# A change to a kernel

A Trainium2 kernel in raw Bass. Each change is traced through the code before it is run; then its result is given, and at the end why.

## The inputs

From the reference program:

~~~python
kernel_name = 'mk_adaln_ffn_d4_seqx_r4_1634b2'
~~~

The reference program's inputs, by name, type and shape:

~~~text
x: float32 [2, 1024, 256]
cond_8: float32 [2, 8]
L0_cond_W_up: float32 [8, 512, 256]
L0_cond_b_up: float32 [8, 512]
L0_cond_W_gate: float32 [8, 512, 256]
L0_cond_b_gate: float32 [8, 512]
L0_cond_W_down: float32 [8, 256, 512]
L0_cond_b_down: float32 [8, 256]
L0_ffn_w_q: float32 [2048, 256]
L0_ffn_keys: float32 [8, 64, 2, 128]
L0_ffn_expert_down: float32 [4096, 256]
L0_ffn_expert_up: float32 [4096, 256]
L0_ffn_norm_w: float32 [256]
L1_cond_W_base: float32 [256, 256]
L1_cond_b_base: float32 [256]
L1_cond_As: float32 [8, 16, 256]
L1_cond_Bs: float32 [8, 256, 16]
L1_ffn_base_W: float32 [256, 256]
L1_ffn_base_b: float32 [256]
L1_ffn_shared_A: float32 [16, 256]
L1_ffn_shared_B: float32 [256, 16]
L1_ffn_routed_A: float32 [6, 16, 256]
L1_ffn_routed_B: float32 [6, 256, 16]
L1_ffn_router_W: float32 [6, 256]
L1_ffn_router_b: float32 [6]
L2_cond_skill_gate: float32 [8, 256, 1024]
L2_cond_skill_up: float32 [8, 256, 1024]
L2_cond_skill_down: float32 [8, 1024, 256]
L2_cond_shared_gate: float32 [256, 1024]
L2_cond_shared_up: float32 [256, 1024]
L2_cond_shared_down: float32 [1024, 256]
L2_ffn_w_gate: float32 [768, 256]
L2_ffn_w_up: float32 [768, 256]
L2_ffn_w_down: float32 [256, 768]
L3_cond_weight: float32 [8, 256, 256]
L3_cond_mask: float32 [256, 256]
L3_cond_bias: float32 [256]
L3_ffn_in_proj_w: float32 [768, 256]
L3_ffn_in_proj_b: float32 [768]
L3_ffn_out_proj_w: float32 [256, 256]
L3_ffn_out_proj_b: float32 [256]
L3_ffn_ln1_g: float32 [256]
L3_ffn_ln1_b: float32 [256]
L3_ffn_ln2_g: float32 [256]
L3_ffn_ln2_b: float32 [256]
L3_ffn_wg: float32 [256, 8]
L3_ffn_w1: float32 [8, 256, 1024]
L3_ffn_b1: float32 [8, 1024]
L3_ffn_w2: float32 [8, 1024, 256]
L3_ffn_b2: float32 [8, 256]
~~~

## The kernel

This version passes the check below. Parts that the changes do not touch are left out, as marked.

~~~python
import itertools
from contextlib import ExitStack
import concourse.bass as bass
from concourse import mybir
F32 = mybir.dt.float32
U32 = mybir.dt.uint32
ALU = mybir.AluOpType
ACT = mybir.ActivationFunctionType
AX_X = mybir.AxisListType.X
P = 128
B, S, D = 2, 1024, 256
T = B * S
# ... lines 13 to 49 left out
class Stage:
# ... lines 51 to 57 left out
    def sb(self, name, shape, dt=F32):
        return self.ctx.enter_context(self.nc.sbuf_tensor(f"{self.name}_{name}", shape, dt))
    def ps(self, name, shape):
        return self.ctx.enter_context(self.nc.psum_tensor(f"{self.name}_{name}", shape, F32))
    def sem(self, name):
        return self.ctx.enter_context(self.nc.semaphore(f"{self.name}_{name}"))
# ... lines 64 to 253 left out
            def mean(q):
                pe.wait_ge(sq_done, (q + 1) * C)
                if q > 0:
                    pe.wait_ge(ms_done, q)
                for c in range(C):
                    mm = pe.matmul(ps_v[:], g.mean_w[:], sq[:, c, :], start=(c == 0), stop=(c == C - 1))
                mm.then_inc(ms_ready, 1)
            def fold(r, part):
                if part == 0:
                    pe.wait_ge(copied, r)
                c = r // 2
                for k in range(part * per_round // 2, (part + 1) * per_round // 2):
                    n = (r % 2) * per_round + k
                    mm = pe.matmul(ps_f[:, k * NKEYS:(k + 1) * NKEYS], g.wq[:, n, c * P:(c + 1) * P], g.keys[:, n, :],
                                   start=(k == 0), stop=True, skip_group_check=True)
                if part == 1:
                    mm.then_inc(folded, 1)
            def left(q):
                b = q // BPB
                pe.wait_ge(out_load[b], 16)
                pe.wait_ge(hid_done, (q + 1) * M0)
                if q > 0:
                    pe.wait_ge(xc_done, q * C)
                for c in range(C):
                    for m in range(M0):
                        mm = pe.matmul(ps_d[:, c, :], w_down[b][:, m, c * P:(c + 1) * P], hid[:, m, :],
                                       start=(m == 0), stop=(m == M0 - 1))
                    mm.then_inc(down_ready, 1)
            pe.wait_ge(pair_ready, 1)
            pe.matmul(ps_f[:, 0:2 * B], ones_row[:], wpair[:], start=True, stop=True).then_inc(pair_spread, 1)
            pe.wait_ge(consts, 6)
            for q in range(NBLK):
                pe.wait_ge(xload[q], 16)
                if q % BPB == 0:
                    pe.wait_ge(in_load[q // BPB], 16)
                for m in range(M0):
                    entered(q, m)
                    if m == 1 and q > 0:
                        mean(q - 1)
                if q == 0:
                    pe.wait_ge(key_load, 32)
                    pe.wait_ge(pair_ready, 2)
                fold(q, 0)
                if q + 1 < NBLK:
                    fold(q, 1)
                left(q)
            fold(NBLK - 1, 1)
            mean(NBLK - 1)
            keep_running(pe, g, ps_u[0][:], 5)
        @block.scalar
        def _(act):
            act.wait_ge(d, 7)
            for b in range(B):
                e = slice(8 * b, 8 * b + 8)
                act.activation(ex[:, e], shifted[:, e], ACT.Exp, accum_out=total[:, b:b + 1]).then_inc(exp_done, 1)
            def deviation(q):
                act.wait_ge(ms_ready, q + 1)
                act.activation(ms[:], ps_v[:], ACT.Sqrt, bias=g.eps[:, 0:1]).then_inc(ms_done, 1)
            act.wait_ge(consts, 6)
            for q in range(NBLK):
                b = q // BPB
                act.wait_ge(out_load[b], 16)
                for m in range(M0):
                    n = q * M0 + m
                    act.wait_ge(up_ready, n + 1)
                    if q > 0:
                        act.wait_ge(hid_done, n - M0 + 1)
                    act.activation(su[:, m, :], ps_u[m % 2][:], ACT.Silu, bias=b_up[b][:, m:m + 1]).then_inc(su_done, 1)
                    if m == 1 and q > 0:
                        deviation(q - 1)
                if q > 0:
                    act.wait_ge(xn_done, q * C)
                for c in range(C):
                    act.wait_ge(down_ready, q * C + c + 1)
                    act.activation(xc[:, c, :], ps_d[:, c, :], ACT.Identity, bias=b_down[b][:, c:c + 1]).then_inc(xc_done, 1)
                    act.wait_ge(xc_done, q * C + c + 1)
                    act.activation(sq[:, c, :], xc[:, c, :], ACT.Square).then_inc(sq_done, 1)
            deviation(NBLK - 1)
GAT = NBLK - 1
GT = TPB
# ... lines 334 to 339 stand in the diff
def early_views(g):
    e = g.early
    return {
        "a_rows": e[:, 0:D], "b_rows": e[:, D:2 * D],
        "w_base": e[:, 2 * D:4 * D].rearrange("p (c d) -> p c d", c=C),
        "cat": e[:, 4 * D:4 * D + C * CAT].rearrange("p (c n) -> p c n", c=C),
        "rb": e[0:LOW, 1772:1772 + D], "cols": e[:, 2028:2028 + 2 * C], "w_rep": e[:, 2032:2032 + B], "rbias": e[:, 2034:2034 + E1],
    }
PB = 256
NPB = (T - BLK) // PB
PT = PB // P
PAIRS = 16
WJ = NJ
WC = 64
CHUNKS = PB // 2 // PAIRS
CPT = CHUNKS // PT
RING = 4
NGRP = NJ // 2
GPC = NGRP // CHUNKS
def peer(nc, a, g):
    with Stage(nc, "peer") as st:
        sb, ps, sem = st.sb, st.ps, st.sem
        down, up = g.down, g.up
        hg = [sb(f"hg{i}", [P, NJ, PB]) for i in range(2)]
        am = [g.early[:].rearrange("p (m n) -> p m n", m=PAIRS)] + [sb(f"am{i}", [P, PAIRS, P]) for i in range(1, RING)]
        bm = [g.route[:].rearrange("p (m j) -> p m j", m=PAIRS)] + [sb(f"bm{i}", [P, PAIRS, WJ]) for i in range(1, RING)]
        xin = sb("xin", [P, C, PB])
        xt = sb("xt", [P, C, PB])
        slots = [sb(f"slots{i}", [P, 3, PB // 2]) for i in range(2)]
        s8 = sb("s8", [P, NG, 8])
        i8 = sb("i8", [P, NG, 8], U32)
        i8f = sb("i8f", [P, NG, 8])
        sums = sb("sums", [P, HEADS, 8, 8])
        f8 = sb("f8", [P, SLOTS])
        p8 = sb("p8", [P, SLOTS], U32)
        rank = sb("rank", [P, 2, SLOTS], U32)
        rankf = sb("rankf", [P, 2, SLOTS])
        oneh = sums[:].rearrange("p h a b -> p (h a) b")
        ij = s8[:].rearrange("p (z g) k -> p z (g k)", z=2)
        ju = sb("ju", [P, SLOTS], U32)
        jb = sb("jb", [P, 2, SLOTS], U32)
        jf = sb("jf", [P, 2, SLOTS])
        codes = sb("codes", [P, 3, SLOTS])
        ps_h = [ps(f"ps_h{i}", [P, 2, PB]) for i in range(2)]
        ps_w = ps("ps_w", [P, 2, PAIRS, WJ])
        ps_o = ps("ps_o", [P, C, PB])
        ps_s = ps("ps_s", [P, 2, BLK])
        ps_t = ps("ps_t", [P, BLK])
        xload, early = sem("xload"), sem("early")
        xt_done, sim_ready, sim_read, vstep, seen = sem("xt_done"), sem("sim_ready"), sem("sim_read"), sem("vstep"), sem("seen")
        codes_done, turned, kept = sem("codes_done"), sem("turned"), sem("kept")
        h_ready, gelu_done = sem("h_ready"), sem("gelu_done")
        a_done, beq_done, b_done = sem("a_done"), sem("beq_done"), sem("b_done")
        w_begun, w_ready, p_done, o_ready, x_done = sem("w_begun"), sem("w_ready"), sem("p_done"), sem("o_ready"), sem("x_done")
        block = st.block()
        per_tile = NG + 1 + 2 * HEADS + 3 + 1 + 2 * 3 + 1 + 2 + 1 + 2
        @block.sync
        def _(sp):
            def load_x(i):
                sp.dma_start(xin[:], a["x"][:, :, bass.ds(i * PB, PB)]).then_inc(xload, 16)
            load_x(0)
            with sp.Fori(1, NPB - 1) as r:
                sp.wait_ge(x_done, r)
                load_x(r)
            sp.wait_ge(w_ready, NPB * CHUNKS)
            v = early_views(g)
            for name, buf in (("l1_a", v["a_rows"]), ("l1_b", v["b_rows"]), ("l1_w", v["w_rep"]), ("l1_wbase", v["w_base"]),
                              ("l1_cols", v["cols"]), ("l1_basew", v["cat"][:, :, 0:D]), ("l1_rw", v["cat"][:, :, D:D + E1]),
                              ("l1_ra", v["cat"][:, :, D + E1:CAT])):
                sp.dma_start(buf, a[name]).then_inc(early, 16)
            sp.dma_start(g.early[E1:LOW, 1772:1772 + D], a["l1_rb"]).then_inc(early, 16)
            sp.dma_start(v["rbias"], a["l1_rbias"].partition_broadcast(P)).then_inc(early, 16)
            sp.wait_ge(x_done, NPB - 1)
            load_x(NPB - 1)
            sp.wait_ge(early, 16 * 10)
        @block.tensor
        def _(pe):
            def scores(i, t):
                n = i * PT + t
                if t == 0:
# ... lines 420 to 634 left out
                    s.did(dve.scalar_tensor_tensor(out=jf[:, 0, :], in0=ij[:, 1, :], scalar=float(NKEYS), in1=ij[:, 0, :],
                                                   op0=ALU.mult, op1=ALU.add))
                    s.did(dve.tensor_scalar(g.wgt[:, t, :], f8[:], 0.0, None, ALU.max))
                    s.settle(dve)
                    s.did(dve.tensor_copy(g.eid[:, t, :], jf[:, 0, :]))
                    s.settle(dve)
                    dve.sem_inc(vstep, per_tile - s.n)
                    return
                s.did(dve.tensor_copy(ju[:], ij[:, 1, :]))
                s.settle(dve)
                s.did(dve.tensor_scalar(jb[:, 0, :], ju[:], 1, None, ALU.bitwise_and))
                s.did(dve.tensor_scalar(jb[:, 1, :], ju[:], 1, None, ALU.logical_shift_right))
                s.settle(dve)
                s.did(dve.tensor_copy(jf[:], jb[:]))
                s.settle(dve)
                dve.wait_ge(turned, n)
                s.did(dve.tensor_copy(codes[:, 1, :], jf[:, 1, :]))
                s.did(dve.tensor_scalar(codes[:, 2, :], f8[:], 0.0, None, ALU.max))
                dve.scalar_tensor_tensor(out=codes[:, 0, :], in0=jf[:, 0, :], scalar=64.0, in1=ij[:, 0, :],
                                         op0=ALU.mult, op1=ALU.add).then_inc(codes_done, 1)
                dve.wait_ge(codes_done, n + 1)
                assert s.n == per_tile, s.n
                yield
            def build(i, c, half):
                if c % CPT == 0:
                    dve.wait_ge(kept, (i * PT + c // CPT + 1) * 6)
                col = slice(c * PAIRS, (c + 1) * PAIRS)
                dve.tensor_tensor(bm[c % RING][:], g.iota_a[:, 0:WJ].unsqueeze(1).to_broadcast([P, PAIRS, WJ]),
                                  slots[half][:, 1, col].unsqueeze(2).to_broadcast([P, PAIRS, WJ]), ALU.is_equal).then_inc(beq_done, 1)
                dve.tensor_tensor(am[c % RING][:], g.iota_a[:].unsqueeze(1).to_broadcast([P, PAIRS, P]),
                                  slots[half][:, 0, col].unsqueeze(2).to_broadcast([P, PAIRS, P]), ALU.is_equal).then_inc(a_done, 1)
            def add_out(i):
                dve.wait_ge(xload, i * 16 + 16)
                dve.wait_ge(o_ready, i + 1)
                dve.tensor_tensor(g.x[:, :, bass.ds(i * PB, PB)], ps_o[:], xin[:], ALU.add).then_inc(x_done, 1)
            def work(i, half, first=False, last=False, route=True):
                for c in range(CHUNKS):
                    n = i * CHUNKS + c
                    at = c + RING - 1
                    if not (last and at >= CHUNKS):
                        dve.wait_ge(w_ready, n)
                        build(i + at // CHUNKS, at % CHUNKS, (half + at // CHUNKS) % 2)
                    if c == 0 and not first and not last:
                        add_out(i - 1)
                    if first:
                        if c % CPT == 0:
                            parts = pick(i + 1, c // CPT)
                        for _ in range(GPC):
                            next(parts)
                    if c == 0:
                        dve.wait_ge(gelu_done, i * NGRP + NGRP + 1)
                    dve.wait_ge(w_ready, n + 1)
                    t0 = c // CPT * P + c % CPT * PAIRS
                    h = hg[half][:].rearrange("p j (z m) -> p z j m", z=PT * 2)
                    z0, m0 = 2 * (c // CPT), c % CPT * PAIRS
                    acts = h[:, z0:z0 + 2, :, m0:m0 + PAIRS]
                    dve.tensor_tensor(acts, ps_w[:].rearrange("p z m j -> p z j m"), acts, ALU.mult).then_inc(p_done, 1)
                if route:
                    for t in range(PT):
                        for _ in pick(i + 2, t):
                            pass
            dve.sem_inc(p_done, 1)
            for t in range(PT):
                for _ in pick(0, t):
                    pass
            for c in range(RING - 1):
                build(0, c, 0)
            work(0, 0, first=True)
            with dve.Fori(0, NPB // 2 - 2) as r:
                work(r * 2 + 1, 1)
                work(r * 2 + 2, 0)
            work(NPB - 3, 1)
            work(NPB - 2, 0, route=False)
            work(NPB - 1, 1, last=True, route=False)
            add_out(NPB - 2)
            for t in range(2):
                for _ in pick(NPB, t, late=True):
                    pass
            add_out(NPB - 1)
            dve.wait_ge(x_done, NPB)
# ... lines 715 to 720 stand in the diff
def lora(nc, a, g):
    with Stage(nc, "lora") as st:
        sb, ps, sem = st.sb, st.ps, st.sem
        v = early_views(g)
        a_rows, b_rows, w_base, cat = v["a_rows"], v["b_rows"], v["w_base"], v["cat"]
        rb, cols, w_rep, rbias = v["rb"], v["cols"], v["w_rep"], v["rbias"]
        b_scaled = [sb(f"b_scaled{b}", [P, D]) for b in range(B)]
        lifted = [sb(f"lifted{b}", [P, C, D]) for b in range(B)]
        joined = [sb("joined0", [P, C, CAT]), g.joined]
        off = g.off
        n_blk, tiles = GAT, GAT * TPB
        logit = sb("logit", [P, tiles, E1])
        peak = sb("peak", [P, tiles])
        ex = sb("ex", [P, tiles, E1])
        gate = sb("gate", [P, tiles, 8])
        g8 = sb("g8", [P, tiles, 8])
        gi = sb("gi", [P, tiles, 8], U32)
        gif = sb("gif", [P, tiles, 8])
        hot = sb("hot", [P, 2, tiles, E1])
        sparse = sb("sparse", [P, tiles, E1])
        total = sb("total", [P, tiles])
        inv = sb("inv", [P, tiles])
        wide = sb("wide", [P, tiles, LOW])
        hs = sb("hs", [LOW, tiles * P])
        hw = [sb(f"hw{i}", [LOW, BLK]) for i in range(2)]
        ps_a = ps("ps_a", [P, C, BLK])
        ps_l = ps("ps_l", [P, tiles, 8])
        ps_h = ps("ps_h", [P, BLK])
        ps_o = [ps(f"ps_o{i}", [P, C, BLK]) for i in range(2)]
        presets, ahead = sem("presets"), sem("ahead")
        scaled, lift_ready, lift_done = sem("scaled"), sem("lift_ready"), sem("lift_done")
        off_done, join_ready, join_done = sem("off_done"), sem("join_ready"), sem("join_done")
        l_ready, ex_done, h_ready, hs_done, vstep = sem("l_ready"), sem("ex_done"), sem("h_ready"), sem("hs_done"), sem("vstep")
        wide_done, w_ready, hw_done, o_ready, x_done = sem("wide_done"), sem("w_ready"), sem("hw_done"), sem("o_ready"), sem("x_done")
        block = st.block()
        all_e = [P, tiles, E1]
        blocks = [slice(q * BLK, (q + 1) * BLK) for q in range(n_blk)]
        low_bank = [ps_h[:], ps_a[:, 0, :], ps_a[:, 1, :]]
        out_bank = [ps_o[0], ps_o[1], ps_a]
        @block.sync
        def _(sp):
            e = sp.value_load(g.pair_idx[0:1, 0:1], min_val=0, max_val=E8 - 1)
            sp.dma_start(g.skill[:], a["skills"][bass.ds(e, 1), :, :].rearrange("a p n -> p (a n)")).then_inc(ahead, 16)
            sp.wait_ge(ahead, 16)
        @block.gpsimd
        def _(pool):
            pool.memset(rb[0:E1, :], 0.0).then_inc(presets, 1)
            pool.memset(gate[:], -1.0).then_inc(presets, 1)
            pool.memset(wide[:], 1.0).then_inc(presets, 1)
            pool.wait_ge(presets, 3)
            for n in range(NRING - 1):
                if n > 0:
                    pool.wait_ge(hs_done, n_blk)
                fetch_rows(pool, g, (g.qw, g.held)[n][:, 0:RROWS * 2 * D].rearrange("p (k n) -> p k n", k=RROWS), n)
        @block.tensor
        def _(pe):
            def lift(b):
                pe.wait_ge(scaled, b + 1)
                for m in range(C):
                    pe.matmul(ps_o[b][:, m, 0:D], b_scaled[b][:, m * P:(m + 1) * P], a_rows, start=True, stop=False)
                    for c in range(C):
                        mm = pe.matmul(ps_o[b][:, m, c * P:(c + 1) * P], w_base[:, c, m * P:(m + 1) * P], g.ident[:],
                                       start=False, stop=(c == C - 1))
                mm.then_inc(lift_ready, 1)
            def offsets():
                for k, (i, n) in enumerate(((0, P), (P, P), (D, LOW))):
                    for m in range(C):
                        mm = pe.matmul(ps_h[0:n, k:k + 1], cat[:, m, i:i + n], cols[:, m:m + 1], start=(m == 0), stop=(m == C - 1))
                mm.then_inc(lift_ready, 1)
            def join(b):
                to = (ps_a, ps_o[0])[b]
                pe.wait_ge(lift_done, b + 1)
                for c in range(C):
                    for m in range(C):
                        mm = pe.matmul(to[:, c, 0:CAT], lifted[b][:, m, c * P:(c + 1) * P], cat[:, m, :], start=(m == 0), stop=(m == C - 1))
                mm.then_inc(join_ready, 1)
            def low(q):
                pe.wait_ge(join_done, max(q // BPB + 1, 1))
                if q == 0:
                    pe.wait_ge(off_done, 2)
# ... lines 801 to 938 left out
def skills(nc, a, g):
    with Stage(nc, "skills") as st:
# ... lines 941 to 970 left out
        dots = sb("dots", [P, 2, RROWS])
        acts = sb("acts", [P, 2, RROWS])
        wacts = sb("wacts", [P, 2, RROWS])
        at3 = slice(GAT * BLK, (GAT + 1) * BLK)
        rows = [t[:, 0:RROWS * 2 * D].rearrange("p (k n) -> p k n", k=RROWS) for t in (g.qw, g.held, g.ring2)]
        xt3 = [t[:, RROWS * 2 * D:RROWS * 2 * D + 2 * D] for t in (g.qw, g.held)]
# ... lines 977 to 1002 left out
        after = {}
# ... lines 1004 to 1006 left out
        after = {name: n for name, (n, _) in after.items()}
# ... lines 1008 to 1016 left out
        def _(dve):
# ... lines 1018 to 1085 left out
            def product(n):
                t = n // (SLOTS // RROWS)
                dve.wait_ge(g.row_load[n % NRING], 16 * RROWS * (n // NRING + 1))
                of = rows[n % NRING][:, :, 0:D]
# ... lines 1090 to 1092 left out
                for k in range(RROWS):
                    dve.scalar_tensor_tensor(out=of[:, k, :], in0=of[:, k, :], scalar=1.0, in1=x, op0=ALU.mult, op1=ALU.mult,
                                             accum_out=dots[:, n % 2, k:k + 1]).then_inc(mul_done, 1)
            def gather(n):
                t, k0 = n // (SLOTS // RROWS), n % (SLOTS // RROWS) * RROWS
                dve.wait_ge(act_done, n + 1)
                then(dve.tensor_tensor(wacts[:, n % 2, :], acts[:, n % 2, :], g.wgt[:, t, k0:k0 + RROWS], ALU.mult))
                for k in range(RROWS):
                    row, by, to = rows[n % NRING][:, k, D:2 * D], wacts[:, n % 2, k:k + 1], sum3[:, t, :]
# ... lines 1102 to 1180 left out
                marks["mixed"] = s.n
                dve.wait_ge(early, 16 * 5)
                for e in range(E3):
                    dve.wait_ge(w2_loads[e % 2], 16 * (e // 2 + 1))
                    for f in range(n_f):
                        by, to = b1[:, f * E3 + e:f * E3 + e + 1], g.part[:, e, :]
                        if f == 0:
                            s.did(dve.tensor_scalar(to, w2[e % 2][:, f, :], by, None, ALU.mult))
                        else:
                            s.did(dve.scalar_tensor_tensor(out=to, in0=w2[e % 2][:, f, :], scalar=by, in1=to, op0=ALU.mult, op1=ALU.add))
                        s.settle(dve)
                    marks["biased", e] = s.n
                    yield
            picks = itertools.chain(pick(2), pick(3))
            dve.wait_ge(block3_step, after["xt_kept"])
            for j in range(len(plan)):
                hidden(j)
                i = j // 2
                if j % 2 == 0 and i < NCH:
                    product(i)
                    next(picks, None)
                if j % 2 == 1 and i < NCH:
                    gather(i)
                if j == TURN3:
                    outcome()
                    chain = gates()
                if TURN3 + 2 <= j < TURN3 + 5:
                    next(chain)
                if j == TURN3 + 5:
                    weighted()
                if j == TURN3 + 6:
                    low_out()
                    rest = late()
                if j > TURN3 + 6:
                    next(rest, None)
                if j >= n_q + 3 and j % n_q == 3:
                    peaks(j // n_q - 1)
            for _ in rest:
                pass
            peaks(NBLK - 1)
            s.settle(dve)
        @block.sync
        def _(sp):
            for name, buf in (("l3_win", g.w_in), ("l3_bin", g.b_in), ("l3_bbot", g.b_bot)):
                sp.dma_start(buf[:], a[name]).then_inc(early, 16)
            def load_skill(b, s, begun):
                e = sp.value_load(g.pair_idx[0:1, b * 8 + s:b * 8 + s + 1], min_val=0, max_val=E8 - 1)
                for i, n in enumerate(begun):
                    at = slice(i * nw // PARTS, (i + 1) * nw // PARTS)
                    if n > 0:
                        sp.wait_ge(g_ready, n)
                    sp.dma_start(w[s][:, at], a["skills"][bass.ds(e, 1), :, at].rearrange("a p n -> p (a n)")).then_inc(wload[s], 16)
            load_skill(0, 1, [i // 2 for i in range(PARTS)])
            for i in range(PARTS):
                at = slice(i * nw // PARTS, (i + 1) * nw // PARTS)
                sp.wait_ge(g_ready, PARTS // 2 + i)
                sp.dma_start(w[2][:, at], a["skill_shared"][:, at]).then_inc(wload[2], 16)
            sp.dma_start(b1[:], a["l3_b1"]).then_inc(early, 16)
            sp.wait_ge(block3_step, after["xt_kept"])
            sp.wait_ge(sim_read, 2)
            sp.dma_start(g.x[:, :, at3], a["x"][:, :, at3]).then_inc(early, 16)
            for s in range(2):
                last = n_q + (s + 1) * M2
                sp.wait_ge(d_ready, last)
                load_skill(1, s, [last + 2 + i for i in range(PARTS)])
            sp.wait_ge(vstep, marks["used", NCH - 1])
            sp.dma_start(g.held[:], a["q_w"]).then_inc(late_load, 16)
            for name, buf in (("l3_w", ws), ("l3_mask", mask)):
                sp.dma_start(buf[:], a[name]).then_inc(late_load, 16)
            for e in range(E3):
                sp.wait_ge(vstep, marks["mixed"] if e < 2 else marks["biased", e - 2])
                sp.dma_start(w2[e % 2][:], a["l3_w2"][e]).then_inc(w2_loads[e % 2], 16)
            sp.wait_ge(early, 16 * 5)
        @block.gpsimd
        def _(pool):
            for t in (gate3[:], wide3):
                pool.memset(t, -1.0 if t is not wide3 else 1.0).then_inc(presets, 1)
            for n in range(NRING - 1, NCH):
                t, k0 = n // (SLOTS // RROWS), n % (SLOTS // RROWS) * RROWS
                if t >= 2 and k0 == 0:
# ... lines 1261 to 1268 stand in the diff
            pool.partition_all_reduce(warm[:, 1:2], warm[:, 0:1], P, bass.bass_isa.ReduceOp.max).then_inc(presets, 1)
            pool.wait_ge(presets, 4)
        @block.tensor
        def _(pe):
            def scores(t):
                if t == 2:
                    pe.wait_ge(block3_step, after["xt_kept"])
                else:
                    pe.wait_ge(sim_read, t - 2)
                for h in range(2):
                    for c in range(C):
                        mm = pe.matmul(spare[h][:], g.x[:, c, GAT * BLK + t * P:GAT * BLK + (t + 1) * P],
                                       g.key_map[:, c, h * BLK:(h + 1) * BLK], start=(c == 0), stop=(c == C - 1))
                mm.then_inc(sim_ready, 1)
            def down(j):
                q, s, m = plan[j]
                pe.wait_ge(hid_done, j + 1)
                if j % n_q == 0 and q > 0:
                    pe.wait_ge(y_done, q * C)
                for c in range(C):
                    mm = pe.matmul(acc[c][:], w_down[s][:, m, c * P:(c + 1) * P], hid[j % 4][:],
                                   start=(s == 0 and m == 0), stop=(s == 2 and m == M2 - 1))
                mm.then_inc(d_ready, 1)
            for c in range(C):
                for t in range(GT):
                    i = t * C + c
                    mm = pe.transpose(spare[t // 2][:, (t % 2) * D + c * P:(t % 2) * D + (c + 1) * P],
                                      g.x[:, c, GAT * BLK + t * P:GAT * BLK + (t + 1) * P], g.ident[:])
            mm.then_inc(block3_step, 1)
            for j, (q, s, m) in enumerate(plan):
                if j == 1:
                    scores(2)
                if j == 16:
                    scores(3)
                if j == TURN3:
                    pe.wait_ge(vstep, marks["used", NCH - 1])
                    pe.wait_ge(hid_done, deep[-1] + 1)
                    for c in range(C):
                        for t in range(GT):
                            mm = pe.transpose(spare[c][:, t * P:(t + 1) * P], sum3[:, t, c * P:(c + 1) * P], g.ident[:])
                    mm.then_inc(block3_step, 1)
                if j == TURN3 + 1:
                    pe.wait_ge(block3_step, after["t_done"])
                    for c in range(C):
                        mm = pe.matmul(spare[0][0:LOW, :], joined3[:, c, D:CAT], g.x[:, c, at3], start=(c == 0), stop=(c == C - 1))
                    mm.then_inc(block3_step, 1)
                if j == TURN3 + 2:
                    pe.wait_ge(block3_step, after["hs_done"])
                    for t in range(GT):
                        mm = pe.matmul(spare[1][:, t * 8:t * 8 + E1], hs3[:, t * P:(t + 1) * P], g.ident[0:LOW, 0:E1], start=True, stop=True)
                    mm.then_inc(block3_step, 1)
                if j == TURN3 + 5:
                    pe.wait_ge(presets, 2)
                    pe.wait_ge(block3_step, after["wide_done"])
                    for t in range(GT):
                        mm = pe.matmul(spare[0][0:LOW, t * P:(t + 1) * P], wide3[:, t, :], g.ident[:], start=True, stop=True)
                    mm.then_inc(block3_step, 1)
                if j == TURN3 + 6:
                    for k in range(C):
                        pe.wait_ge(block3_step, after["hw_done"])
                        for c in range(C):
                            pe.matmul(spare[1 - k][:], joined3[:, c, k * P:(k + 1) * P], g.x[:, c, at3], start=(c == 0), stop=False)
                        pe.matmul(spare[1 - k][:], rb[:, k * P:(k + 1) * P], hw3, start=False, stop=True).then_inc(block3_step, 1)
                if j == GAT * n_q:
                    pe.wait_ge(block3_step, after["x_done"])
                if m == 0 and q % BPB == 0 and (q, s) != (0, 0):
                    pe.wait_ge(wload[s], 16 * PARTS * (q // BPB + (s > 0)) if s < 2 else 16 * PARTS)
                if j == deep[0]:
                    pe.wait_ge(sim_read, 2)
                for weight, to, free, ready in ((w_gate[s], ps_g[bank[j]], gelu_done, g_ready),
                                                (w_up[s], ps_u[bank[j]], hid_done, u_ready)):
                    if last_in[j] >= 0:
                        pe.wait_ge(free, last_in[j] + 1)
                    for c in range(C):
                        mm = pe.matmul(to[:], weight[:, c, m * P:(m + 1) * P],
                                       g.x[:, c, q * BLK:(q + 1) * BLK], start=(c == 0), stop=(c == C - 1))
                    mm.then_inc(ready, 1)
                if j > 1:
                    down(j - 2)
            down(len(plan) - 2)
# ... lines 1349 to 1351 left out
        def _(act):
# ... lines 1353 to 1357 left out
            def hidden_rows(n):
                act.wait_ge(mul_done, RROWS * (n + 1))
# ... lines 1360 to 1830 left out
def tail(nc, a, g, out):
    with Stage(nc, "tail") as st:
# ... lines 1833 to 1854 left out
        before = sb("before", [P, NT + 1, E3])
# ... lines 1856 to 1886 left out
        fetched = [16 * RROWS * len(range(i, NCH, NRING)) for i in range(NRING)]
        scattered = fetched[0] + 16 * NT
        per = NT // len(slot_load)
        def landed(p):
            return (scattered if p % NRING == 0 else fetched[p % NRING]) + 16 * 2 * (p // NRING + 1)
# ... lines 1892 to 1894 left out
        def _(dve):
# ... lines 1896 to 1955 left out
            def mix(p):
                dve.wait_ge(g.row_load[p % NRING], landed(p))
# ... lines 1958 to 2014 left out
        def _(pool):
# ... lines 2016 to 2027 left out
            for p in range(NPAIR):
                pool.wait_ge(n_done, p + 1)
                pool.wait_ge(vstep, marks["slot", p])
                for t in range(2 * p, 2 * p + 2):
                    pool.indirect_dma_start(g.slot_rows, bass.IndirectOffsetOnAxis(ap=slot[:, t:t + 1], axis=0),
                                            y1t[:, t, :], None).then_inc(g.row_load[0], 16)
            pool.wait_ge(spread_done, 1)
            pool.wait_ge(t_ready, NPAIR)
            pool.wait_ge(g.row_load[0], scattered)
# ... lines 2037 to 2043 left out
            for p in range(NPAIR):
                if p >= NRING:
                    pool.wait_ge(g.row_load[p % NRING], landed(p - NRING))
                for t in range(2 * p, 2 * p + 2):
                    pool.indirect_dma_start(held[:, t, :], None, g.out_rows, bass.IndirectOffsetOnAxis(ap=row[:, t:t + 1], axis=0)
                                            ).then_inc(g.row_load[p % NRING], 16)
# ... lines 2050 to 2206 left out
        def _(sp):
# ... lines 2208 to 2213 left out
            sp.wait_ge(g.row_load[0], scattered)
# ... lines 2215 to 2226 left out
def program(nc, a, out):
    g = Held()
    with ExitStack() as ctx:
# ... lines 2230 to 2248 left out
        g.row_load = [ctx.enter_context(nc.semaphore(f"all_row_load{i}")) for i in range(NRING)]
# ... lines 2250 to 2268 left out
        with ExitStack() as layer:
            g.qw = layer.enter_context(nc.sbuf_tensor("layer2_qw", [P, 3 * NQW], F32))
            with Stage(nc, "four") as four:
                g.four = FourBits(four, g.q4)
                g.skill = four.sb("skill", [P, SKILL])
                g.ring2 = four.sb("ring2", [P, RROWS * 2 * D])
# ... lines 2275 to 2346 left out
~~~

## The check

Each version is built for the chip and then run in the instruction-level simulator with its race detector on. The run must end, and the outputs must be finite and agree with the reference within bounds. A version can fail by a data race, a semaphore race, a deadlock, NaN or inf, wrong values, a read of memory that it has not written, or a refusal by the build. The simulator fills memory that was never written with NaN and refuses most reads of bytes that still belong to an earlier tile. The race detector takes semaphore waits and drains, with what follows from them, as order. Queue order serves between TensorE's matmuls and transposes, except in the row-tile case below; on another engine it does not order a compute instruction's write after an earlier compute instruction's read, whatever the distance. It also counts as data races, when nothing orders them, two engines on one PSUM bank and 32-partition quadrant, reads included; two matmuls from different row tiles of one tiling mode into one bank and quadrant; and two Pool instructions in which different Q7 cores both read or both write the same 16 partitions, the cores being counted from each operand's start partition. A wait on an engine's compute instruction covers its earlier compute instructions. Most reads of SBUF or PSUM bytes last written under another tensor's name are refused, padding included.

## Change 1, to the kernel above

~~~diff
--- before.py
+++ after.py
@@ -334,6 +334,7 @@
 RROWS = 8
 NCH = GT * SLOTS // RROWS
 NRING = 3
+FLIGHT = 3
 TURN3 = 2 * NCH + 1
 LOW = E1 + R1ALL
 CAT = D + LOW
@@ -715,6 +716,9 @@
 def fetch_rows(pool, g, to, n):
     per = SLOTS // RROWS
     for k in range(RROWS):
+        landed = n * RROWS + k - FLIGHT
+        if landed >= 0:
+            pool.wait_ge(g.row_load[landed // RROWS % NRING], 16 * (landed // RROWS // NRING * RROWS + landed % RROWS + 1))
         at = n % per * RROWS + k
         pool.indirect_dma_start(to[:, k, :], None, g.table, bass.IndirectOffsetOnAxis(ap=g.eid[:, n // per, at:at + 1], axis=0)
                                 ).then_inc(g.row_load[n % NRING], 16)
@@ -1261,8 +1265,6 @@
                     pool.wait_ge(vstep, marks["eid", t])
                 if n >= NRING:
                     pool.wait_ge(vstep, marks["used", n - NRING])
-                if n % 2 == 0:
-                    pool.wait_ge(g.row_load[(n - 1) % NRING], 16 * RROWS * ((n - 1) // NRING + 1))
                 fetch_rows(pool, g, rows[n % NRING], n)
             pool.memset(warm[:, 0:1], 0.0).then_inc(presets, 1)
             pool.wait_ge(presets, 3)
~~~

### Trace

1. The diff, hunk by hunk.
 - Hunk 1 adds the module constant `FLIGHT = 3`.
 - Hunk 2 adds a `pool.wait_ge` on `g.row_load[...]` before each row gather in `fetch_rows`, from the fourth gather on. Destination, index column and increment are unaltered.
 - Hunk 3 drops the wait on `row_load[(n - 1) % NRING]` for even `n` in the `skills` Pool loop.

2. Names. `FLIGHT`, `RROWS` and `NRING` are module globals, which `fetch_rows` reads only when it runs. `landed` is local to `fetch_rows`, and the function of that name in `tail` is local there. There is no clash. No new operand or buffer appears; the added instruction is a semaphore wait on the Pool queue.

3. The new count by hand, with 8 gathers per `n`, each ending in `.then_inc(g.row_load[n % NRING], 16)`.
 - n=0, k=0..2: `landed` is -3..-1, so no wait. Three gathers go out, all on `row_load[0]`.
 - n=0, k=3: `landed`=0, wait `row_load[0] >= 16`.
 - n=0, k=7: `landed`=4, wait `row_load[0] >= 80`.
 - n=1, k=0: `landed`=5, wait `row_load[0] >= 96`; k=2 gives `landed`=7, wait 128; k=3 gives `landed`=8, wait `row_load[1] >= 16`.
 - n=3, k=0: `landed`=21, wait `row_load[2] >= 96`; k=3 gives `landed`=24, wait `row_load[0] >= 16*(8+1)=144`.
 - The last n, k=7: `landed` is that n's k=4, wait 16*(8*(n//3)+5).
 The arithmetic names the intended total each time.

4. Can any of these waits block for ever? Each threshold counts only gathers issued at least three places earlier on the same Pool queue. Those complete without the waiting gather, so every threshold is reached. At n=1 the wait `hs_done` in `lora` comes before `fetch_rows`, as before. No deadlock comes from the counts.

5. Does hunk 3 uncover a buffer? The overwrite of `rows[n % NRING]` is still guarded by `pool.wait_ge(vstep, marks["used", n - NRING])`. The reader still waits for the full group: `dve.wait_ge(g.row_load[n % NRING], 16 * RROWS * (n // NRING + 1))`. The next gathers on that semaphore come only after the group was used, so at that point 128 per turn means every issued gather landed. The data accesses stay ordered by those two lines. The dropped wait only throttled the queue, and it too named a full-group total.

6. Can a new wait be met by increments other than those it names? At n=0, k=3, gathers 0, 1 and 2 are all issued with no wait among them, all on `row_load[0]`. Together they can supply 48, and the wait asks for 16. The DMA page of the Trainium skill states that each of 16 engines posts its own +1 as it finishes. It also says that two DMAs in flight sharing one semaphore let a wait pass on the later one's early increments, advising one semaphore per in-flight slot. Being on one Pool queue gives no remedy: the same page says that nothing orders DMAs across the 16 engines. So 16 can be made of, say, 10 from gather 0 and 6 from gather 1. The suspicion stands.

7. Is that confined to the start? At n=0, k=4 the wait is 32 with gathers 1, 2 and 3 possibly in flight on the same semaphore: the same fault. At n=1, k=0 the wait is 96 while gathers 6 and 7 may add up to 128. Only k=2 of each n≥1 waits for a total (128 per turn) equal to all that has been issued on its semaphore. So almost every added wait is ambiguous. The passing lines differ in kind: `landed(p)` in `tail` adds 16*2, both gathers of the pair, and `early` in `peer` is awaited at 16*10, all ten loads.

8. Does the ambiguity spoil values? The waits only hold back issue; the data waits are the full totals in step 5. Values should be right, so neither F nor B should come ahead of it. The deepest in-flight count falls, so descriptor space is no worse.

9. Weighing. The first gather group, issued in `lora`, meets the wait `row_load[0] >= 16` with three unordered DMAs able to satisfy it, on every schedule. The check names such a wait a semaphore race. Deadlock, data races and values close by steps 4, 5 and 8. The remaining doubt is whether the detector treats gathers of one Pool queue as completing in order, which the Trainium skill contradicts. The forecast is a refusal for a semaphore race.

Verdict before the run: it fails with a semaphore race (chance of passing: 17 in 100).

### Result

The version failed with a semaphore race.

~~~text
SemaphoreRace: Pool (I-6860) waits for semaphore $100 all_row_load0 >= 16, which can be met by Pool (I-6851) (incremented it to 16) and also by Pool (I-6857) (incremented it to 48): on hardware the wait may pass after either.
~~~

## Trying a fix

Step 6 found this: the wait `all_row_load0 >= 16` (I-6860) stands before the gather n=0, k=3. The increment to 16 (I-6851) is gather 0's, and the one to 48 (I-6857) is gather 2's. A repair needs one semaphore per in-flight slot, with every reader's count following it.

~~~diff
--- before.py
+++ after.py
@@ -335,5 +335,5 @@
 NCH = GT * SLOTS // RROWS
 NRING = 3
-FLIGHT = 3
+FLIGHT = NRING
 TURN3 = 2 * NCH + 1
 LOW = E1 + R1ALL
@@ -717,10 +717,10 @@
     per = SLOTS // RROWS
     for k in range(RROWS):
-        landed = n * RROWS + k - FLIGHT
-        if landed >= 0:
-            pool.wait_ge(g.row_load[landed // RROWS % NRING], 16 * (landed // RROWS // NRING * RROWS + landed % RROWS + 1))
+        i = n * RROWS + k
+        if i >= FLIGHT:
+            pool.wait_ge(g.row_load[i % FLIGHT], 16 * (i // FLIGHT))
         at = n % per * RROWS + k
         pool.indirect_dma_start(to[:, k, :], None, g.table, bass.IndirectOffsetOnAxis(ap=g.eid[:, n // per, at:at + 1], axis=0)
-                                ).then_inc(g.row_load[n % NRING], 16)
+                                ).then_inc(g.row_load[i % FLIGHT], 16)
 def lora(nc, a, g):
     with Stage(nc, "lora") as st:
@@ -1090,5 +1090,6 @@
             def product(n):
                 t = n // (SLOTS // RROWS)
-                dve.wait_ge(g.row_load[n % NRING], 16 * RROWS * (n // NRING + 1))
+                for i in range(FLIGHT):
+                    dve.wait_ge(g.row_load[i], 16 * len(range(i, (n + 1) * RROWS, FLIGHT)))
                 of = rows[n % NRING][:, :, 0:D]
                 x = xt3[t // 2][:, (t % 2) * D:(t % 2 + 1) * D]
@@ -1887,5 +1888,5 @@
         block = st.block()
         marks = {}
-        fetched = [16 * RROWS * len(range(i, NCH, NRING)) for i in range(NRING)]
+        fetched = [16 * len(range(i, NCH * RROWS, FLIGHT)) for i in range(NRING)]
         scattered = fetched[0] + 16 * NT
         per = NT // len(slot_load)
~~~

Each Pool wait now names every increment issued on its semaphore. In `product`, a later gather's increment follows the counted ones, because Pool waited for those before issuing it. `fetched` carries the new totals into `scattered` and `landed`. The risks are a left-out line that still uses the old count per group, and a detector that misses the chain through Pool. The printed uses all agree, so a pass is likely. Chance of passing: 86 in 100.

The patched version passed the check.

The pass confirms the slot counts. The patch cures the fault, keeps the window of three and adds no order beyond it; it gives up choosing `FLIGHT` apart from `NRING`. "A repair needs one semaphore per in-flight slot" is too strong: waiting, before each three gathers, for everything issued would also be exact. The patched version was not run on a chip, and no run tested the `fetched` hunk alone.

## Why change 1 failed

Among equal increments of DMAs in flight on one semaphore, an uncounted one is safe only if ordered after the wait or after the counted increments; here neither held. The Trainium skill's DMA page supports this. Before the change, each printed Pool wait on `row_load` named everything issued on its semaphore so far.

On a chip the wait could indeed pass early, but it only paces issue. Data stay guarded by the full-group wait in `product` and `marks["used", n - NRING]`, so no wrong data follows in the printed code (not run).

The trace in hindsight. The forecast was right, and for the reported cause. Step 6 decided it. Recounting step 3 confirms 16, 80, 96, 128, then 96 at n=3, k=0 and 144 at k=3. Step 7's exception also holds: at k=2 of n≥1 the wait is a full group.

The result settles step 9's doubt: gathers of one Pool queue are not taken to complete in order. Step 8's view that values stay right was not run, since the race ended the version first. Step 5's reading of the removed wait as a throttle agrees with the patched version, which passes without that wait, though with exact waits in `fetch_rows`.

To carry over. When a change throttles DMAs by waiting for a partial count on a semaphore that several in-flight DMAs increment, check whether the count equals everything issued on it so far. If it does not, and the later DMAs are not ordered after the counted increments or after the wait, their increments can meet the wait.
